# A change to a kernel

A Trainium2 kernel in raw Bass. Each change is traced through the code before it is run; then its result is given, and at the end why.

## The inputs

From the reference program:

~~~python
kernel_name = 'mk_gnn_resnorm_d4_gnn_r16_e42ae9'
~~~

The reference program's inputs, by name, type and shape:

~~~text
x: float32 [6250, 128]
src: int32 [100000]
dst: int32 [100000]
edge_attr_4: float32 [100000, 4]
edge_attr_8: float32 [100000, 8]
node_vec1: float32 [6250, 1]
L0_gnn_w_lin1_s: float32 [32, 32]
L0_gnn_w_lin1_v: float32 [32, 32]
L0_gnn_fc_w1: float32 [8, 64]
L0_gnn_fc_w2: float32 [64, 128]
L0_gnn_w_lin2_s: float32 [64, 32]
L0_gnn_w_lin2_v: float32 [64, 32]
L1_gnn_W0: float32 [128, 256]
L1_gnn_b0: float32 [256]
L1_gnn_W1: float32 [256, 256]
L1_gnn_b1: float32 [256]
L1_gnn_W2: float32 [256, 256]
L1_gnn_b2: float32 [256]
L1_gnn_W3: float32 [256, 128]
L1_gnn_b3: float32 [128]
L1_gnn_a0: float32 [1]
L1_gnn_a1: float32 [1]
L1_gnn_a2: float32 [1]
L1_gnn_g0: float32 [256]
L1_gnn_beta0: float32 [256]
L1_gnn_g1: float32 [256]
L1_gnn_beta1: float32 [256]
L1_gnn_g2: float32 [256]
L1_gnn_beta2: float32 [256]
L2_gnn_W_self: float32 [128, 128]
L2_gnn_b_self: float32 [128]
L2_gnn_W_neigh: float32 [128, 128]
L2_gnn_b_neigh: float32 [128]
L3_gnn_W_src: float32 [128, 128]
L3_gnn_W_dst: float32 [128, 128]
L3_gnn_att_src: float32 [2, 64]
L3_gnn_att_dst: float32 [2, 64]
L3_gnn_bias: float32 [128]
L3_gnn_prelu_w: float32 [128]
~~~

## The kernel

This version passes the check below. Parts that the changes do not touch are left out, as marked.

~~~python
import numpy as np
import concourse.bass as bass
from concourse import mybir
# ... lines 4 to 9 stand in the diff
AX = mybir.AxisListType
P = 128
N = 6250
E = 100000
D = 128
HID = 256
MUL = 32
NT = -(-N // P)
NB = NT + 1
LASTN = N - (NT - 1) * P
TC = -(-E // P)
TAIL = E - (TC - 1) * P
PADKEY = NT * P
G8 = 8
NG = 104
RING = 4
NCH = NG * G8
assert NCH >= (TC * P + NB * (P - 1)) // P
SCG = TC // G8
REST = TC - SCG * G8
PW = 136
EV, SRC, LO = 128, 131, 132
# ... lines 32 to 38 left out
HEADS, CH = 2, 64
# ... lines 40 to 42 left out
        self.sem, self.n = sem, 0
class Steps:
    def __init__(self, eng, count):
        self.eng, self.c, self.turn, self.per, self.k = eng, count, None, 0, 0
    def loop(self, turn, per):
        self.turn, self.per, self.k = turn, per, 0
# ... lines 49 to 61 left out
    def wait(self, but=0):
        self.eng.wait_ge(self.c.sem, self.reached() - but)
class Chip:
    def __init__(self, nc, ctx):
        self.nc, self.ctx = nc, ctx
        sb = self.sb
        self.ps = ctx.enter_context(nc.psum_tensor("ps", [P, 8, 512], F32))
# ... lines 69 to 71 left out
        self.iota = sb("iota", [P, P])
# ... lines 73 to 79 left out
        self.meta = {k: sb(f"meta_{k}", [P, NCH, 2]) for k in ("dst", "src")}
        self.bin_of = {k: sb(f"bin_of_{k}", [1, NCH], I32) for k in ("dst", "src")}
        self.idx = sb("idx", [P, 4, G8], I32)
        self.rows = sb("rows", [P, 2, G8, GW])
        self.hot = sb("hot", [P, 2, G8, P])
        self.pay = sb("pay", [P, 2, G8, PW])
        self.iota_c = self.hot[0:64, 0, :, :].rearrange("p j n -> p (j n)")[:, 0:NCH]
        sem = self.sem
# ... lines 88 to 92 left out
        self.load = sem("load_done")
        self.store = sem("store_done")
# ... lines 95 to 98 left out
        self.mm = sem("chunk_multiplied")
        self.added = sem("chunk_added")
    def sb(self, name, shape, dt=F32):
        return self.ctx.enter_context(self.nc.sbuf_tensor(name, shape, dt))
    def sem(self, name):
        return Count(self.ctx.enter_context(self.nc.semaphore(name)))
    def hold(self, eng, count, value):
        eng.wait_ge(count.sem, value)
        eng.sem_inc(self.held.sem, 1)
def tiles(ap, n, width):
    return ap.rearrange("(n p) f -> p n f", p=P)
def setup(c, A, s):
    nc = c.nc
    with nc.Block() as block:
        @block.gpsimd
        def _(pool):
# ... lines 115 to 119 left out
            pool.affine_select(out=c.ident[:, :], in_=c.ident[:, :], compare_op=ALU.not_equal, fill=1.0,
                               base=0, pattern=[[-1, P]], channel_multiplier=1)
            pool.affine_select(out=c.upper[:, :], in_=c.upper[:, :], compare_op=ALU.is_ge, fill=1.0,
                               base=0, pattern=[[-1, P]], channel_multiplier=1)
            pool.iota(c.iota[:, :], pattern=[[1, P]], base=0, channel_multiplier=0,
                      allow_small_or_imprecise_dtypes=True)
            pool.iota(c.iota_b[:, :], pattern=[[1, NB]], base=0, channel_multiplier=0,
                      allow_small_or_imprecise_dtypes=True)
            pool.iota(c.iota_c[:, :], pattern=[[1, NCH]], base=0, channel_multiplier=0,
                      allow_small_or_imprecise_dtypes=True)
# ... lines 130 to 149 left out
        def _(sp):
            sp.wait_ge(c.dve.sem, 2)
            for k in ("dst", "src"):
                sp.dma_start(s.key[k][:, 0:TC - 1], A[k + "_main"]).then_inc(s.keys_loaded.sem, 16)
                sp.dma_start(s.key[k][0:TAIL, TC - 1:TC], A[k + "_tail"]).then_inc(s.keys_loaded.sem, 16)
            sp.wait_ge(s.keys_loaded.sem, 64)
    c.ready.n = 1
    c.pool.n = 3
def sort_dve(c, s, dve, k, banks):
    key, binf, lof, pos, base = s.key[k], s.binf, s.lof[k], s.pos[k], s.base[k]
    masks, runs = (s.mask, s.mask2), (s.run, s.run2)
    st = Steps(dve, c.dve)
    st(dve.tensor_scalar(s.ki[:, :], key[:, :], 7, None, ALU.arith_shift_right))
    st(dve.tensor_scalar(s.kl[:, :], key[:, :], P - 1, None, ALU.bitwise_and)).wait()
    st(dve.tensor_copy(binf[:, :], s.ki[:, :]))
    st(dve.tensor_copy(lof, s.kl[:, :])).wait()
# ... lines 166 to 177 left out
    st(dve.tensor_scalar(s.ci[:, :], c.ps[:, banks[0], 0:NB], float(P - 1), None, ALU.add)).wait()
    st(dve.tensor_scalar(s.cj[:, :], s.ci[:, :], 7, None, ALU.arith_shift_right)).wait()
    st(dve.tensor_copy(s.nch[:, :], s.cj[:, :])).wait()
    st(dve.tensor_tensor_scan(s.inc[:, :], c.ones[:, 0:NB], s.nch[:, :], 0.0, ALU.mult, ALU.add)).wait()
    st(dve.tensor_tensor(s.exc[:, :], s.inc[:, :], s.nch[:, :], ALU.subtract)).wait()
    dve.sem_inc(s.ended.sem, 1)
    st(dve.tensor_scalar(s.exc[:, :], s.exc[:, :], float(P), -1.0, ALU.mult, ALU.add)).wait()
    st(dve.tensor_tensor(base[:, :], s.exc[:, :], c.ps[:, banks[1], 0:NB], ALU.add)).wait()
    dve.wait_ge(s.turned.sem, s.turned.n + 1)
    st(dve.tensor_copy(s.end_t[0:NB, :], c.ps[0:NB, banks[2], 0:1])).wait()
# ... lines 188 to 190 left out
    half = NCH // 2
    for i, bank in enumerate((banks[3], banks[0])):
        st(dve.tensor_copy(c.bin_of[k][0:1, i * half:(i + 1) * half], c.ps[0:1, bank, 0:half]))
    with dve.Fori(0, NB // 2) as b:
# ... lines 195 to 198 left out
        for i in range(2):
            st.wait(but=1)
            st(dve.tensor_tensor_scan(runs[i], s.one_row[:, :], masks[i], base[:, bass.ds(b * 2 + i, 1)],
                                      ALU.mult, ALU.add))
        for i in range(2):
            c.hold(dve, c.dve, st.reached() - (1 - i))
            st(dve.copy_predicated(pos[:, :], masks[i].bitcast(U32), runs[i]))
    st.end(NB // 2)
    st.wait()
    st(dve.tensor_copy(s.ki[:, :], pos[:, :])).wait()
    st(dve.tensor_scalar(s.kl[:, :], s.ki[:, :], P - 1, None, ALU.bitwise_and))
# ... lines 210 to 216 stand in the diff
    pe.matmul(c.ps[:, banks[1], 0:NB], c.upper[:, :], s.cnt[:, :], start=True, stop=True).then_inc(s.summed.sem, 1)
    pe.wait_ge(s.ended.sem, s.ended.n + 1)
    pe.transpose(c.ps[0:NB, banks[2], 0:P], s.inc[:, :], c.ident[:, :]).then_inc(s.turned.sem, 1)
    pe.wait_ge(s.passed.sem, s.passed.n + 1)
    half = NCH // 2
    for i, bank in enumerate((banks[3], banks[0])):
        last = pe.matmul(c.ps[0:1, bank, 0:half], c.ones[0:NT, 0:1], s.past[0:NT, i * half:(i + 1) * half],
                         start=True, stop=True)
    last.then_inc(s.binned.sem, 1)
# ... lines 226 to 228 left out
def fields(c, s, dve, index, place, of_index, of_place):
    st = Steps(dve, c.dve)
    st(dve.tensor_copy(s.run[:, :], s.key[index][:, :])).wait()
    st(dve.scalar_tensor_tensor(of_index, s.run[:, :], float(PADKEY), s.run[:, :], ALU.is_lt, ALU.mult))
    st(dve.tensor_copy(of_place, s.lof[place])).wait()
def sort_dst(c, A, s):
    nc = c.nc
    with nc.Block() as block:
        @block.vector
        def _(dve):
            sort_dve(c, s, dve, "dst", (4, 5, 6, 7))
            fields(c, s, dve, "src", "dst", s.fld[:, :, 4], s.fld[:, :, 5])
        @block.tensor
        def _(pe):
            sort_pe(c, s, pe, (4, 5, 6, 7))
        @block.sync
        def _(sp):
            sp.dma_start(s.attr[:, 0:TC - 1, :], A["ea4_main"]).then_inc(s.attr_loaded.sem, 16)
            sp.dma_start(s.attr[0:TAIL, TC - 1, :], A["ea4_tail"]).then_inc(s.attr_loaded.sem, 16)
            for dst, src in s.weights:
# ... lines 249 to 255 stand in the diff
            view = s.dst_rows.rearrange("(p j) w -> p (j w)", p=P)
            src = c.pay[:, :, :, :].rearrange("p h g w -> p (h g w)")
            with act.Fori(0, NG // 2) as i:
# ... lines 259 to 265 stand in the diff
    turns = total // per
    for h in range(per):
        body(0, h)
    with eng.Fori(1, turns - (ahead > 0)) as i:
        for h in range(per):
            body(i, h)
    if ahead:
        for h in range(per):
            body(turns - 1, h)
def after(i, h, by=1, per=2):
# ... lines 276 to 278 left out
def first(i):
    return isinstance(i, int) and i == 0
def at(q, per, start, n):
    if isinstance(q, int):
        return slice(q * per + start, q * per + start + n)
    return bass.ds(q * per + start, n)
def scatter_dst(c, A, s):
    nc = c.nc
    m = s.m
    n0 = SCG // 2
    def all_groups(eng, body):
        groups(eng, SCG, lambda i, h: body(i, h, G8))
        body(n0, 0, G8)
        body(n0, 1, REST)
    with nc.Block() as block:
        @block.sync
        def _(sp):
            def load(i, h, n):
                q = 2 * i + h
                width = G8 * P if n == G8 else E - SCG * G8 * P
                if not first(i):
                    sp.wait_ge(m.h_mm.sem, q * 2 - 2 + m.h_mm.n)
                sp.dma_start(s.ea8[:, h, 0:width], A["ea8"][:, at(q, G8 * P, 0, width)]).then_inc(m.ea[h].sem, 16)
            all_groups(sp, load)
        @block.tensor
        def _(pe):
            def mlp(i, h, n):
# ... lines 306 to 313 left out
                for b in range(2):
# ... lines 315 to 317 left out
                    for j in range(min(4, n - 4 * b)):
                        last = pe.matmul(c.ps[:, 2 + b, j * P:(j + 1) * P], s.hid[:, b, j * P:(j + 1) * P],
                                         s.fc2[:, :], start=True, stop=True)
                    last.then_inc(m.w_mm.sem, 1)
            groups(pe, SCG // 2, lambda i, h: mlp(i, h, G8))
            sort_pe(c, s, pe, (4, 5, 6, 7))
            with pe.Fori(SCG // 4, n0) as i:
                mlp(i, 0, G8)
                mlp(i, 1, G8)
            mlp(n0, 0, G8)
            mlp(n0, 1, REST)
# ... lines 329 to 335 stand in the diff
                q = 2 * i + h
                for b in range(2):
                    w = min(512, n * P - 512 * b)
                    act.wait_ge(m.h_mm.sem, q * 2 + (m.h_mm.n + b + 1))
                    if not (first(i) and h == 0):
                        act.wait_ge(m.w_mm.sem, q * 2 + (m.w_mm.n + b - 1))
                    nc.scalar.activation(s.hid[:, b, 0:w], c.ps[0:64, b, 0:w], ACT.Silu).then_inc(m.silu.sem, 1)
                if not first(i):
# ... lines 344 to 346 left out
                for b in range(2):
# ... lines 348 to 352 left out
                    for j in range(k):
                        last = nc.scalar.activation(to[:, j, :, 0, :], w4[:, j, :, 0, :], ACT.Copy,
                                                    scale=s.attr[:, at(q, G8, 4 * b + j, 1), 0])
                    last.then_inc(m.copied.sem, 1)
# ... lines 357 to 360 left out
        def _(pool):
            pool.wait_ge(s.prefilled.sem, s.prefilled.n)
            def send(i, h, n):
                c.hold(pool, m.copied, i * 4 + (h * 2 + m.copied.n + 2))
                for j in range(n):
                    pool.indirect_dma_start(s.dst_rows, bass.IndirectOffsetOnAxis(ap=c.idx[:, h, j:j + 1], axis=0),
                                            c.pay[:, h, j, :], None).then_inc(m.sc[h].sem, 16)
            all_groups(pool, send)
            pool.wait_ge(m.sc[0].sem, m.sc[0].n + 16 * G8 * (n0 + 1))
            pool.wait_ge(m.sc[1].sem, m.sc[1].n + 16 * (G8 * n0 + REST))
    for x in (m.h_mm, m.silu, m.w_mm, m.copied):
        x.n += 2 * (SCG + 1)
    m.ea[0].n += 16 * (n0 + 1)
    m.ea[1].n += 16 * (n0 + 1)
# ... lines 375 to 417 stand in the diff
        skip_runtime_bounds_check_because="the sort makes them from 0 to NB - 1")
    return vals
def one_hot(c, h, places):
    c.nc.vector.tensor_tensor(c.hot[:, h, :, :], c.iota[:, :].unsqueeze(1).broadcast_to([P, G8, P]),
                              places.broadcast_to([P, G8, P]), ALU.is_equal).then_inc(c.hot_ready.sem, 1)
def add_chunk(c, dve, q, j, bin_, width, product):
    dve.wait_ge(c.mm.sem, q * G8 + (c.mm.n + j + 1))
    if not (first(q) and j == 0):
        dve.wait_ge(c.added.sem, q * G8 + (c.added.n + j))
    to = c.acc[:, bass.ds(bin_, 1), 0:width]
    c.nc.vector.tensor_tensor(to, to, product, ALU.add).then_inc(c.added.sem, 1)
def end_pass(c, per=2):
# ... lines 430 to 435 left out
def messages(c, s, table):
# ... lines 437 to 440 left out
    with nc.Block() as block:
        @block.sync
        def _(sp):
            def load(i, r):
                q = RING * i + r
                if not first(i):
                    c.hold(sp, c.mm, q * G8 + (c.mm.n - (RING - 1) * G8))
                    sp.wait_ge(m.kept.sem, q + (m.kept.n - RING + 1))
                sp.dma_start(s.pay4[:, r, :, :], rows3[:, at(q, G8, 0, G8), :]).then_inc(m.pay[r].sem, 16)
            groups(sp, NG, load, per=RING)
        @block.scalar
        def _(act):
            def indices(i, r):
                q = RING * i + r
                act.wait_ge(m.pay[r].sem, i * 16 + (m.pay[r].n + 16))
                if not first(i):
                    act.wait_ge(m.prod.sem, q * 2 + (m.prod.n - 2 * (RING - 1)))
                nc.scalar.activation(c.idx[:, r, :], s.pay4[:, r, :, SRC], ACT.Copy).then_inc(c.idx_ready.sem, 1)
                nc.scalar.activation(c.meta["dst"][:, at(q, G8, 0, G8), :], s.pay4[:, r, :, SRC:SRC + 2],
                                     ACT.Copy).then_inc(m.kept.sem, 1)
            def scaled(i, r):
# ... lines 462 to 464 left out
                act.wait_ge(m.pay[r].sem, i * 16 + (m.pay[r].n + 16))
                if not (first(i) and r < 2):
                    act.wait_ge(m.prod.sem, q * 2 + (m.prod.n - 2))
                for j in range(G8):
                    w13 = s.pay4[:, r, j, 0:P].rearrange("p (t u) -> p t u", t=4)[:, 1:4:2, :]
                    for a in range(3):
                        last = nc.scalar.activation(s.wev[:, r % 2, j, a, :, :], w13, ACT.Copy,
                                                    scale=s.pay4[:, r, j, EV + a:EV + a + 1])
# ... lines 473 to 478 left out
        def _(pool):
            groups(pool, NG, ring_gather(c, pool, table, D), per=RING)
        @block.vector
        def _(dve):
            def hot(i, r):
# ... lines 484 to 516 left out
            def reduce(i, r):
                q = RING * i + r
                bins = load_bins(c, mybir.EngineType.DVE, "dst", q)
# ... lines 520 to 535 left out
        def _(pe):
            def product(i, r):
                q = RING * i + r
                pe.wait_ge(c.hot_ready.sem, q + (c.hot_ready.n + 1))
                for j in range(G8):
                    if j % 4 == 0:
                        pe.wait_ge(m.prod.sem, q * 2 + (m.prod.n + j // 4 + 1))
                    if not (first(i) and r == 0):
                        pe.wait_ge(c.added.sem, q * G8 + (c.added.n + j - G8 + 1))
# ... lines 545 to 556 left out
def ring_indices(c, act, k, used, per):
    def body(i, r):
        q = RING * i + r
        if not first(i):
            act.wait_ge(used.sem, q * per + (used.n - (RING - 1) * per))
        c.nc.scalar.activation(c.idx[:, r, :], c.meta[k][:, at(q, G8, 0, G8), 0], ACT.Copy).then_inc(c.idx_ready.sem, 1)
    return body
def ring_gather(c, pool, table, width):
    def body(i, r):
        c.hold(pool, c.idx_ready, i * RING + (r + c.idx_ready.n + 1))
        for j in range(G8):
            pool.indirect_dma_start(ring_rows(c, r, width)[:, j, :], None, table,
                                    bass.IndirectOffsetOnAxis(ap=c.idx[:, r, j:j + 1], axis=0)
                                    ).then_inc(c.gathered[r].sem, 16)
    return body
def copy_indices(c, act, k):
    def body(i, h):
        q = 2 * i + h
        if not first(i):
            act.wait_ge(c.mm.sem, q * G8 + (c.mm.n - G8))
        c.nc.scalar.activation(c.idx[:, h, :], c.meta[k][:, at(q, G8, 0, G8), 0], ACT.Copy).then_inc(c.idx_ready.sem, 1)
    return body
def gather_rows(c, pool, table, to):
    def body(i, h):
        c.hold(pool, c.idx_ready, i * 2 + (h + c.idx_ready.n + 1))
        for j in range(G8):
            pool.indirect_dma_start(to(h, j), None, table,
# ... lines 584 to 600 stand in the diff
                    dve.wait_ge(c.mm.sem, q * G8 + (c.mm.n - G8))
# ... lines 602 to 611 stand in the diff
                pe.wait_ge(c.hot_ready.sem, q + (c.hot_ready.n + 1))
# ... lines 613 to 622 stand in the diff
    def tiles_of(eng, body):
        body(0)
        with eng.Fori(1, NB // 2 - 1) as i:
            body(i)
        body(NB // 2 - 1)
    last_ = lambda i: isinstance(i, int) and i == NB // 2 - 1
    with nc.Block() as block:
        @block.scalar
        def _(act):
            def fill(k, slot, free):
                if free:
                    act.wait_ge(m.turned.sem, k + (m.turned.n - 1))
                feed(k, slot).then_inc(m.fed.sem, 1)
            def body(i):
# ... lines 637 to 639 left out
                for slot in range(2):
# ... lines 641 to 644 left out
                    nc.scalar.activation(s.ut[0:part_width, slot, 0:parts * P], c.ps[0:part_width, slot, 0:parts * P],
                                         ACT.Copy).then_inc(m.back.sem, 1)
# ... lines 647 to 650 left out
        def _(pe):
            def turn(k, slot, free):
# ... lines 653 to 655 left out
                for a in range(parts):
                    last = pe.transpose(c.ps[0:part_width, slot, a * P:(a + 1) * P],
                                        s.u[:, slot, a * part_width:(a + 1) * part_width], c.ident[:, :])
                last.then_inc(m.turned.sem, 1)
            def body(i):
                if first(i):
                    turn(0, 0, False)
                for slot in range(2):
                    k = 2 * i + slot
                    if not (last_(i) and slot == 1):
                        turn(k + 1, 1 - slot, not (first(i) and slot == 0))
                    pe.wait_ge(m.back.sem, k + (m.back.n + 1))
# ... lines 668 to 674 stand in the diff
        @block.vector
        def _(dve):
            st = Steps(dve, c.dve)
            def body(i):
                st.loop(i, 2 * steps)
# ... lines 680 to 686 stand in the diff
    for x in (m.fed, m.turned, m.back, m.multiplied, m.taken):
        x.n += NB
def one(k):
    return slice(k, k + 1) if isinstance(k, int) else bass.ds(k, 1)
def stats(c, s, st, k, ap):
    c.hold(st.eng, st.c, st.reached())
    return c.nc.vector.bn_stats(s.st6[:, one(k), :].rearrange("p a b -> p (a b)"), ap)
def moments(c, s, dve, width):
    v, st = c.nc.vector, Steps(dve, c.dve)
# ... lines 696 to 699 left out
    st(v.tensor_tensor(var, ve, vo, ALU.add)).wait()
    st(v.tensor_scalar(mean, mean, 0.5, None, ALU.mult))
    st(v.tensor_tensor(mo, mo, mo, ALU.mult))
    st(v.tensor_scalar(var, var, 1.0 / width, None, ALU.mult)).wait()
# ... lines 704 to 710 left out
def root(c, s, to, src, bias, width=None):
    nc = c.nc
    m = s.m
    with nc.Block() as block:
        @block.scalar
        def _(act):
            if width:
                act.wait_ge(m.moments.sem, m.moments.n + 1)
            nc.scalar.activation(to, src, ACT.Sqrt, bias=bias).then_inc(m.rooted.sem, 1)
        @block.vector
        def _(dve):
            if width:
                moments(c, s, dve, width)
                dve.wait_ge(c.dve.sem, c.dve.n)
                dve.sem_inc(m.moments.sem, 1)
            dve.wait_ge(m.rooted.sem, m.rooted.n + 1)
            Steps(dve, c.dve)(nc.vector.reciprocal(to, to))
    m.rooted.n += 1
    m.moments.n += bool(width)
def normalise(c, s, self_term=False, clear=False, table=None, out=None):
    nc = c.nc
    root(c, s, c.rstd[:, :], c.mv[:, :, 1], c.eps[:, 0:1], D)
    with nc.Block() as block:
        @block.vector
        def _(dve):
            st = Steps(dve, c.dve)
            for g in range(NSEG):
                x = seg(c.x, g)
                st(nc.vector.tensor_tensor(x, x, spread(seg(c.mv, g)[:, :, 0], D), ALU.subtract)).wait()
                last = nc.vector.tensor_tensor(x, x, spread(seg(c.rstd, g), D), ALU.mult)
                if self_term:
                    st(last).wait()
                    last = nc.vector.tensor_tensor(seg(c.acc, g)[:, :, 0:D], x, spread(seg(c.dinv, g), D), ALU.mult)
                last.then_inc(s.m.part.sem, 1)
            if clear:
                nc.vector.memset(c.acc[:, :, :], 0.0)
        @block.sync
        def _(sp):
            for g in range(NSEG):
                sp.wait_ge(s.m.part.sem, s.m.part.n + g + 1)
                src = seg(c.acc, g)[:, :, 0:D] if self_term else seg(c.x, g)
# ... lines 752 to 767 left out
        def _(sp):
            for g in range(NSEG):
                sp.dma_start(tiles(table, NB, width)[:, g * SEGT:(g + 1) * SEGT, :], seg(src, g)).then_inc(c.store.sem, 16)
            sp.wait_ge(c.store.sem, c.store.n + 16 * NSEG)
    c.store.n += 16 * NSEG
def clear_acc(c, value=0.0):
# ... lines 774 to 776 left out
        def _(dve):
            Steps(dve, c.dve)(nc.vector.memset(c.acc[:, :, :], value))
# ... lines 779 to 809 left out
        def _(pool):
            for g in range(NSEG):
                a = seg(c.acc, g)[:, :, 0:HID]
                pool.wait_ge(m.centred.sem, m.centred.n + g + 1)
                pool.tensor_tensor(a, a, over(gain[:, :], SEGT), ALU.mult).then_inc(c.pool.sem, 1)
                pool.wait_ge(c.pool.sem, c.pool.n + g + 1)
                pool.tensor_tensor(a, a, over(shift[:, :], SEGT), ALU.add).then_inc(m.shifted.sem, 1)
        @block.scalar
        def _(act):
            for g in range(NSEG):
                act.wait_ge(m.cut.sem, m.cut.n + g + 1)
                e = s.ex[:, g % 2, :, :]
                nc.scalar.activation(e, e, ACT.Exp).then_inc(m.powered.sem, 1)
        @block.sync
        def _(sp):
            if table is not None:
                for g in range(NSEG):
                    sp.wait_ge(m.part.sem, m.part.n + g + 1)
                    sp.dma_start(tiles(table, NB, HID)[:, g * SEGT:(g + 1) * SEGT, :],
                                 seg(c.acc, g)[:, :, 0:HID]).then_inc(c.store.sem, 16)
                sp.wait_ge(c.store.sem, c.store.n + 16 * NSEG)
# ... lines 831 to 846 left out
        def _(dve):
            st = Steps(dve, c.dve)
            for g in range(NSEG):
                a, x = seg(c.acc, g)[:, :, 0:D], seg(c.x, g)
                st(nc.vector.tensor_tensor(a, a, spread(seg(c.dinv, g), D), ALU.mult))
                st(nc.vector.tensor_tensor(x, x, over(s.b3[:, :], SEGT), ALU.add)).wait()
                st(nc.vector.tensor_tensor(x, x, a, ALU.add))
            st.wait()
            tile_stats(c, s, dve, st)
def add_gat(c, s):
    nc = c.nc
    with nc.Block() as block:
        @block.vector
        def _(dve):
            st = Steps(dve, c.dve)
            two = lambda ap: ap.rearrange("p n (h u) -> p n h u", h=HEADS)
            sums = two(c.acc[:, :, 0:D + HEADS])
# ... lines 864 to 894 left out
    half = NCH // 2
# ... lines 896 to 899 left out
            st(nc.vector.tensor_copy(s.bin_row[0:1, :], c.bin_of["dst"][:, :])).wait()
# ... lines 901 to 911 left out
        def _(pe):
            pe.wait_ge(s.m.fed.sem, s.m.fed.n + 1)
            for i in range(2):
                last = pe.matmul(c.ps[:, i, 0:half], c.ones[0:1, :], s.bin_row[0:1, i * half:(i + 1) * half],
                                 start=True, stop=True)
            last.then_inc(s.m.turned.sem, 1)
    s.m.fed.n += 1
    s.m.turned.n += 1
def attend(c, s, table):
    nc = c.nc
    m = s.m
    HW = CH + 1
    width = HEADS * HW
# ... lines 925 to 927 left out
    with nc.Block() as block:
# ... lines 929 to 978 left out
        def _(pool):
            groups(pool, NG, ring_gather(c, pool, table, width), per=RING)
        @block.vector
        def _(dve):
# ... lines 983 to 996 left out
            def node_scores(i, r):
                q = RING * i + r
                bins = load_bins(c, mybir.EngineType.DVE, "dst", q)
# ... lines 1000 to 1025 left out
            def weigh(i, r):
# ... lines 1027 to 1030 left out
                z, rows = s.z[:, :, :], heads(ring_rows(c, r, width))
# ... lines 1032 to 1042 left out
            def add(q, r, j, bin_):
# ... lines 1044 to 1053 left out
            def body(i, r):
# ... lines 1055 to 1065 left out
                bins = load_bins(c, mybir.EngineType.DVE, "dst", q)
# ... lines 1067 to 1081 left out
        def _(pe):
            def turn(i, r, j):
# ... lines 1084 to 1088 left out
                last = pe.transpose(c.ps[:, 2 + j // 4, (j % 4) * P:(j % 4 + 1) * P], hot_of(r)[:, j, :],
# ... lines 1090 to 1092 left out
            def flip(i, r):
                q = RING * i + r
                for b in range(4):
# ... lines 1096 to 1098 left out
                    for k in range(2 * HEADS):
                        last = pe.transpose(c.ps[:, b % 2, k * P:(k + 1) * P], s.hot_v[:, 2 * b + k // 2, k % 2, :],
                                            c.ident[:, :])
                    last.then_inc(m.flipped.sem, 1)
            def look_up(i, r):
                q = RING * i + r
                pe.wait_ge(m.maxed.sem, q + (m.maxed.n + 1))
                for b in range(2):
                    pe.wait_ge(m.back.sem, q * 2 + (m.back.n + b + 1))
                    for j in range(4 * b, 4 * b + 4):
                        last = pe.matmul(c.ps[:, 4, 4 * j:4 * j + 4], s.hot_t[:, j, :], s.nt8[:, j, :],
                                         start=True, stop=True)
                last.then_inc(m.looked.sem, 1)
            def product(i, r):
# ... lines 1113 to 1116 left out
                for j in range(G8):
                    before = j - 3 if j >= 3 else (-2, -1, -3)[j]
# ... lines 1119 to 1141 left out
def prepare_weights(c, s):
    nc = c.nc
    v = nc.vector
    with nc.Block() as block:
        @block.sync
        def _(sp):
            sp.wait_ge(c.store.sem, c.store.n)
        @block.scalar
        def _(act):
            act.wait_ge(c.load.sem, c.load.n)
            nc.scalar.activation(s.sig[:, :], s.sig[:, :], ACT.Exp, scale=-1.0).then_inc(s.m.rooted.sem, 1)
        @block.vector
        def _(dve):
            st = Steps(dve, c.dve)
            dve.wait_ge(c.load.sem, c.load.n)
# ... lines 1157 to 1159 left out
            scale = 0.25 * (2 * MUL) ** -0.5
# ... lines 1161 to 1164 left out
            st(v.tensor_tensor(s.attw[:, 1, :], s.wdst[:, :], s.att[:, 1, :], ALU.mult)).wait()
# ... lines 1166 to 1168 left out
            st(v.tensor_scalar(s.sig[:, :], s.sig[:, :], 1.0, None, ALU.add)).wait()
# ... lines 1170 to 1179 left out
def gnn(nc, A, out, upto=None):
    with ExitStack() as ctx:
        c = Chip(nc, ctx)
        s = Scratch()
        sb = c.sb
        flat = c.acc[:, :, :].rearrange("p n w -> p (n w)")
        at_ = [0]
        def lay(width, dt=F32):
            a = flat[:, at_[0]:at_[0] + width]
            at_[0] += width
            return a if dt is F32 else a.bitcast(dt)
        s.key = {k: lay(TC, I32) for k in ("dst", "src")}
        s.lof = {k: lay(TC) for k in ("dst", "src")}
        s.pos = {k: lay(TC) for k in ("dst", "src")}
        s.binf, s.mask, s.run, s.one_row = (lay(TC) for _ in range(4))
# ... lines 1195 to 1201 stand in the diff
            "p (r j w) -> p r j w", r=4, j=G8)
        s.cnt, s.nch, s.inc, s.exc = (sb(n, [P, NB]) for n in ("bin_count", "bin_chunks", "bin_end", "bin_start"))
        s.ci, s.cj = (sb(n, [P, NB], I32) for n in ("bin_count_i", "bin_chunks_i"))
# ... lines 1205 to 1211 stand in the diff
            "p (g n w) -> p g n w", g=2, n=SEGT)
        s.hot_t = s.prod[:, :, :, :].rearrange("p j a n -> p (j a n)")[:, 0:G8 * P].rearrange("p (j n) -> p j n", j=G8)
        s.ea8 = s.hot_v[0:8, :, :, :].rearrange("p j a n -> p (j a n)")[:, 0:2 * G8 * P].rearrange(
            "p (h n) -> p h n", h=2)
        s.hid = s.prod[0:64, :, :, :].rearrange("p j a n -> p (j a n)")[:, 0:1024].rearrange("p (b n) -> p b n", b=2)
        s.wt = c.pay[:, 0, :, 0:D + HEADS]
        s.z = c.pay[:, 1, :, 0:HEADS]
        s.u = sb("u", [P, 2, HID])
        s.dot = s.u[:, :, :].rearrange("p a n -> p (a n)")[:, 0:4 * 3 * MUL].rearrange(
            "p (j a u) -> p j a u", j=4, a=3)
        s.wev = s.hot_v[:, :, :, :].rearrange("p j a n -> p (j a n)").rearrange(
            "p (h j a t u) -> p h j a t u", h=2, j=G8, a=3, t=2)
        s.ut = sb("ut", [P, 2, 4 * P])
# ... lines 1225 to 1230 stand in the diff
        s.drop = sb("drop", [P, G8, HEADS])
        s.factor = sb("factor", [P, 2, G8, HEADS])
        s.nt8 = sb("nt8", [P, G8, 2 * HEADS])
        s.mask8 = s.prod[:, :, :, :].rearrange("p j a n -> p (j a n)")[:, G8 * P:2 * G8 * P].rearrange(
# ... lines 1235 to 1273 left out
        for i in range(3):
            s.weights += [(s.lin1[MUL + i:P:3, MUL * (i + 1):MUL * (i + 2)], A["L0_gnn_w_lin1_v"]),
                          (s.b[i][:, :], each(A[f"L1_gnn_b{i}"])), (s.gain[i][:, :], each(A[f"L1_gnn_g{i}"])),
# ... lines 1277 to 1283 stand in the diff
        t6 = dram("table_gat", (NB * P, D + HEADS))
        s.prefilled = c.sem("rows_prefilled")
        s.attr_loaded = c.sem("edge_vectors_loaded")
# ... lines 1287 to 1293 left out
        m.copied = c.sem("payload_ready")
        m.masked = c.sem("masks_ready")
        m.flipped = c.sem("masked_scores_turned")
# ... lines 1297 to 1303 stand in the diff
        m.fed = c.sem("tile_fed")
        m.turned = c.sem("tile_turned")
        m.back = c.sem("turned_tile_back")
        m.multiplied = c.sem("tile_multiplied")
        m.taken = c.sem("tile_taken")
# ... lines 1309 to 1315 left out
        m.reduced = c.sem("scores_reduced")
        m.looked = c.sem("node_scores_looked_up")
        m.scored = c.sem("edge_scores_ready")
# ... lines 1319 to 1325 stand in the diff
    nc = c.nc
    t0, t1, t2, t3, t4, t5, t6 = tables
    ps, acc, x = c.ps, c.acc, c.x
# ... lines 1329 to 1331 left out
    def dump():
        with nc.Block() as block:
            @block.sync
            def _(sp):
                sp.dma_start(tiles(out[0:(NT - 1) * P, :], 0, 0), x[:, 0:NT - 1, :]).then_inc(c.store.sem, 16)
                sp.dma_start(out[(NT - 1) * P:N, :], x[0:LASTN, NT - 1, :]).then_inc(c.store.sem, 16)
                sp.wait_ge(c.store.sem, c.store.n + 32)
    setup(c, A, s)
# ... lines 1340 to 1346 stand in the diff
        return v.tensor_copy(flat(acc[:, one(k), 0:D]), ps[:, bank, 0:D])
    node_product(c, s, feed_x, 1, P, [(0, s.lin1[:, :], 0, D, True, True)], 0, take_rows)
    write_table(c, acc[:, :, 0:D], t0, D)
    with nc.Block() as block:
        @block.vector
        def _(dve):
            v.memset(acc[:, :, :], 0.0)
            Steps(dve, c.dve)(v.memset(s.prod[:, :, :, :], 1.0))
# ... lines 1355 to 1371 left out
    def feed_scaled(width):
        def feed(k, slot):
            return nc.scalar.activation(s.u[:, slot, 0:width], flat(acc[:, one(k), 0:width]), ACT.Copy,
                                        scale=c.dinv[:, one(k)])
        return feed
    def take_conv(l):
        def take(st, k, bank):
            y = flat(acc[:, one(k), 0:HID])
# ... lines 1380 to 1390 stand in the diff
    def feed_acc(k, slot):
        return nc.scalar.activation(s.u[:, slot, :], flat(acc[:, one(k), 0:HID]), ACT.Copy)
    node_product(c, s, feed_acc, 2, P, [(a, s.w3[:, a * D:(a + 1) * D], 0, D, a == 0, a == 1) for a in range(2)],
                 0, take_rows)
    write_table(c, acc[:, :, 0:D], t4, D)
    aggregate(c, "dst", t4, D, D)
    add_gcn(c, s)
    normalise(c, s, table=t5, clear=True)
# ... lines 1399 to 1402 left out
        def _(dve):
            Steps(dve, c.dve)(v.memset(c.rows[:, :, :, D:D + 1], 1.0))
# ... lines 1405 to 1407 left out
        def _(dve):
            st = Steps(dve, c.dve)
            st(v.tensor_scalar(s.has[:, :], acc[:, :, D], 0.0, None, ALU.is_gt))
            st(v.tensor_scalar(s.rcnt[:, :], acc[:, :, D], 1.0, None, ALU.max)).wait()
            st(v.reciprocal(s.rcnt[:, :], s.rcnt[:, :]))
# ... lines 1413 to 1415 left out
    def take_mean(st, k, bank):
        t, y = s.ex[:, 0, 0, 0:D], flat(x[:, one(k), :])
        st(v.scalar_tensor_tensor(t, s.bneigh[:, :], s.has[:, one(k)], ps[:, bank, 0:D], ALU.mult, ALU.add)).wait()
        st(v.tensor_tensor(t, t, s.bself[:, :], ALU.add)).wait()
# ... lines 1420 to 1423 left out
    normalise(c, s, table=t5)
# ... lines 1425 to 1465 left out
~~~

## The check

Each version is built for the chip and then run in the instruction-level simulator with its race detector on. The run must end, and the outputs must be finite and agree with the reference within bounds. A version can fail by a data race, a semaphore race, a deadlock, NaN or inf, wrong values, a read of memory that it has not written, or a refusal by the build. The simulator fills memory that was never written with NaN and refuses most reads of bytes that still belong to an earlier tile. The race detector takes semaphore waits and drains, with what follows from them, as order. Queue order serves between TensorE's matmuls and transposes, except in the row-tile case below; on another engine it does not order a compute instruction's write after an earlier compute instruction's read, whatever the distance. It also counts as data races, when nothing orders them, two engines on one PSUM bank and 32-partition quadrant, reads included; two matmuls from different row tiles of one tiling mode into one bank and quadrant; and two Pool instructions in which different Q7 cores both read or both write the same 16 partitions, the cores being counted from each operand's start partition. A wait on an engine's compute instruction covers its earlier compute instructions. Most reads of SBUF or PSUM bytes last written under another tensor's name are refused, padding included.

## Change 1, to the kernel above

~~~diff
--- before.py
+++ after.py
@@ -4,6 +4,7 @@
 from contextlib import ExitStack
 F32 = mybir.dt.float32
 I32 = mybir.dt.int32
+F16 = mybir.dt.float16
 U32 = mybir.dt.uint32
 ALU = mybir.AluOpType
 ACT = mybir.ActivationFunctionType
@@ -210,7 +211,8 @@
     st(dve.tensor_scalar(s.kh[:, :], s.ki[:, :], 7, None, ALU.arith_shift_right)).wait()
     st(dve.tensor_copy(s.run[:, :], s.kl[:, :]))
     st(dve.tensor_copy(s.mask[:, :], s.kh[:, :])).wait()
-    st(dve.scalar_tensor_tensor(pos[:, :], s.run[:, :], float(NCH), s.mask[:, :], ALU.mult, ALU.add)).wait()
+    st(dve.scalar_tensor_tensor(pos[:, :], s.run[:, :], float(NCH if k == "dst" else 1024), s.mask[:, :],
+                                ALU.mult, ALU.add)).wait()
 def sort_pe(c, s, pe, banks):
     pe.wait_ge(s.counted.sem, s.counted.n + 1)
     pe.matmul(c.ps[:, banks[0], 0:NB], c.ones[:, :], s.cnt[:, :], start=True, stop=True)
@@ -249,7 +251,6 @@
                 sp.dma_start(dst, src).then_inc(c.load.sem, 16)
             sp.dma_start(c.x[:, 0:NT - 1, :], tiles(A["x"][0:(NT - 1) * P, :], NT - 1, D)).then_inc(c.load.sem, 16)
             sp.dma_start(c.x[0:LASTN, NT - 1, :], A["x"][(NT - 1) * P:N, :]).then_inc(c.load.sem, 16)
-            sp.dma_start(s.src_rows.rearrange("(p j) w -> p j w", p=P), c.meta["src"][:, :, :]).then_inc(c.store.sem, 16)
         @block.scalar
         def _(act):
             width = 2 * G8 * PW
@@ -259,7 +260,6 @@
                 act.dma_start(view[:, bass.ds(i * width, width)], src).then_inc(s.prefilled.sem, 16)
     end_sort(s)
     c.load.n += 16 * (len(s.weights) + 2)
-    c.store.n += 16
     s.prefilled.n += 16 * (NG // 2)
     s.attr_loaded.n += 32
 def groups(eng, total, body, ahead=0, per=2):
@@ -329,7 +329,10 @@
         @block.vector
         def _(dve):
             sort_dve(c, s, dve, "src", (4, 5, 6, 7))
-            fields(c, s, dve, "dst", "src", s.fsrc[:, :, 0], s.fsrc[:, :, 1])
+            st = Steps(dve, c.dve)
+            st(dve.tensor_copy(s.run[:, :], s.key["dst"][:, :])).wait()
+            st(dve.scalar_tensor_tensor(s.vsrc, s.run[:, :], 256.0, s.lof["src"], ALU.mult, ALU.add)).wait()
+            st(dve.tensor_scalar(s.vsrc, s.vsrc, 1.0, None, ALU.add))
         @block.scalar
         def _(act):
             def payload(i, h, n):
@@ -375,43 +378,39 @@
     end_sort(s)
     m.sc[0].n += 16 * G8 * (n0 + 1)
     m.sc[1].n += 16 * (G8 * n0 + REST)
-def scatter_src(c, s):
-    nc = c.nc
-    m = s.m
-    n0 = SCG // 2
-    def all_groups(eng, body):
-        groups(eng, SCG, lambda i, h: body(i, h, G8))
-        body(n0, 0, G8)
-        body(n0, 1, REST)
-    with nc.Block() as block:
-        @block.scalar
-        def _(act):
-            def payload(i, h, n):
-                q = 2 * i + h
-                if not first(i):
-                    act.wait_ge(m.ss[h].sem, i * (16 * G8) + m.ss[h].n)
-                nc.scalar.activation(c.idx[:, h, 0:n], s.pos["src"][:, at(q, G8, 0, n)], ACT.Copy)
-                nc.scalar.activation(s.small[:, h, 0:n, :], s.fsrc[:, at(q, G8, 0, n), :],
-                                     ACT.Copy).then_inc(m.small.sem, 1)
-            all_groups(act, payload)
+def keep_src(c, s):
+    nc = c.nc
+    with nc.Block() as block:
+        @block.vector
+        def _(dve):
+            st = Steps(dve, c.dve)
+            st(dve.tensor_copy(s.kept_place, s.pos["src"]))
+            st(dve.tensor_copy(s.kept_value, s.vsrc))
+def split_src(c, s, dve):
+    st = Steps(dve, c.dve)
+    st(dve.memset(s.columns[:, :, TC:NCH], 0.0))
+    for i, kept in enumerate((s.kept_place, s.kept_value)):
+        st(dve.tensor_copy(s.col_i, kept)).wait()
+        st(dve.tensor_scalar(s.col_h, s.col_i, 10, None, ALU.arith_shift_right)).wait()
+        st(dve.tensor_scalar(s.col_i, s.col_i, 1023, None, ALU.bitwise_and)).wait()
+        st(dve.tensor_copy(s.columns[:, 2 * i, 0:TC], s.col_h))
+        st(dve.tensor_copy(s.columns[:, 2 * i + 1, 0:TC], s.col_i)).wait()
+def ranges(c, s):
+    with c.nc.Block() as block:
         @block.gpsimd
         def _(pool):
-            def send(i, h, n):
-                c.hold(pool, m.small, i * 2 + (h + m.small.n + 1))
-                for j in range(n):
-                    pool.indirect_dma_start(s.src_rows, bass.IndirectOffsetOnAxis(ap=c.idx[:, h, j:j + 1], axis=0),
-                                            s.small[:, h, j, :], None).then_inc(m.ss[h].sem, 16)
-            all_groups(pool, send)
-        @block.sync
-        def _(sp):
-            sp.wait_ge(m.ss[0].sem, m.ss[0].n + 16 * G8 * (n0 + 1))
-            sp.wait_ge(m.ss[1].sem, m.ss[1].n + 16 * (G8 * n0 + REST))
-            sp.dma_start(c.meta["src"][:, :, :], s.src_rows.rearrange("(p j) w -> p j w", p=P)).then_inc(c.load.sem, 16)
-            sp.wait_ge(c.load.sem, c.load.n + 16)
-    m.small.n += SCG + 1
-    m.ss[0].n += 16 * G8 * (n0 + 1)
-    m.ss[1].n += 16 * (G8 * n0 + REST)
-    c.load.n += 16
+            pool.iota(s.wide, pattern=[[1, NCH]], base=0, channel_multiplier=0,
+                      allow_small_or_imprecise_dtypes=True)
+            pool.iota(s.narrow, pattern=[[1, P]], base=0, channel_multiplier=0,
+                      allow_small_or_imprecise_dtypes=True)
+def join_src(c, s, dve):
+    v, st = c.nc.vector, Steps(dve, c.dve)
+    st(v.tensor_copy(s.sum_i, s.sums[:, 1, :])).wait()
+    st(v.tensor_scalar(s.sum_h, s.sum_i, 8, None, ALU.arith_shift_right))
+    st(v.tensor_scalar(s.sum_i, s.sum_i, 255, None, ALU.bitwise_and)).wait()
+    st(v.tensor_copy(s.sums[:, 1, :], s.sum_h))
+    st(v.tensor_scalar(c.meta["src"][:, :, 1], s.sum_i, -1.0, None, ALU.add)).wait()
+    st(v.scalar_tensor_tensor(c.meta["src"][:, :, 0], s.sums[:, 0, :], 4.0, s.sums[:, 1, :], ALU.mult, ALU.add))
 def load_bins(c, eng, k, q):
     _, vals = c.nc.values_load_multi_w_load_instructions(
         c.bin_of[k][0:1, at(q, G8, 0, G8)], engines=[eng], min_val=0, max_val=NB - 1,
@@ -584,17 +583,56 @@
                                     bass.IndirectOffsetOnAxis(ap=c.idx[:, h, j:j + 1], axis=0)
                                     ).then_inc(c.gathered[h].sem, 16)
     return body
-def aggregate(c, k, table, width, used):
-    nc = c.nc
+def slot_of(c, j, used):
+    return c.ps[:, j // 2, (j % 2) * HID:(j % 2) * HID + used]
+def aggregate(c, k, table, width, used, s=None, columns=(0, 0), before=None):
+    nc = c.nc
+    n0, per = columns
+    half = NCH // 2
+    m = s.m if s else None
+    step = G8 // per if per else 0
+    last_ = n0 + per * NG == NCH
     with nc.Block() as block:
         @block.scalar
         def _(act):
-            groups(act, NG, copy_indices(c, act, k))
+            copy = copy_indices(c, act, k)
+            def value(q, j):
+                t = q * per + j
+                act.wait_ge(m.column.sem, t + (m.column.n + 1))
+                if not (first(q) and j < 4):
+                    act.wait_ge(m.placed.sem, t + (m.placed.n - 3))
+                for i in range(2):
+                    last = nc.scalar.activation(s.row_val[:, j % 4, i, :], s.row_hot[:, j % 4, :], ACT.Copy,
+                                                scale=s.columns[:, 2 + i, at(q, per, n0 + j, 1)])
+                last.then_inc(m.valued.sem, 1)
+            def body(i, h):
+                q = 2 * i + h
+                copy(i, h)
+                for j in range(per):
+                    value(q, j)
+            groups(act, NG, body)
+            if per and last_:
+                act.wait_ge(m.placed.sem, m.placed.n + NG * per)
+                for i in range(2):
+                    for b in range(2):
+                        last = nc.scalar.activation(s.sums[:, i, b * half:(b + 1) * half],
+                                                    c.ps[:, 4 + 2 * i + b, 0:half], ACT.Copy)
+                last.then_inc(m.evicted.sem, 1)
         @block.gpsimd
         def _(pool):
             groups(pool, NG, gather_rows(c, pool, table, lambda h, j: c.rows[:, h, j, 0:width]))
         @block.vector
         def _(dve):
+            if before:
+                before(dve)
+            def column(q, j):
+                t = q * per + j
+                if not (first(q) and j < 4):
+                    dve.wait_ge(m.placed.sem, t + (m.placed.n - 3))
+                nc.vector.tensor_scalar(s.col_hot[:, j % 4, :], s.wide, s.columns[:, 1, at(q, per, n0 + j, 1)], None,
+                                        ALU.is_equal)
+                nc.vector.tensor_scalar(s.row_hot[:, j % 4, :], s.narrow, s.columns[:, 0, at(q, per, n0 + j, 1)], None,
+                                        ALU.is_equal).then_inc(m.column.sem, 1)
             def reduce(i, h):
                 q = 2 * i + h
                 if not first(i):
@@ -602,10 +640,21 @@
                 one_hot(c, h, c.meta[k][:, at(q, G8, 0, G8), 1:2])
                 bins = load_bins(c, mybir.EngineType.DVE, k, q)
                 for j in range(G8):
-                    add_chunk(c, dve, q, j, bins[j], used, c.ps[:, j:j + 1, 0:used])
+                    if per and j % step == 0:
+                        column(q, j // step)
+                    add_chunk(c, dve, q, j, bins[j], used, slot_of(c, j, used).unsqueeze(1))
             groups(dve, NG, reduce)
         @block.tensor
         def _(pe):
+            def place(q, j):
+                t = q * per + j
+                pe.wait_ge(m.valued.sem, t + (m.valued.n + 1))
+                opens = first(q) and j == 0 and n0 == 0
+                for i in range(2):
+                    for b in range(2):
+                        last = pe.matmul(c.ps[:, 4 + 2 * i + b, 0:half], s.row_val[:, j % 4, i, :],
+                                         s.col_hot[:, j % 4, b * half:(b + 1) * half], start=opens, stop=True)
+                last.then_inc(m.placed.sem, 1)
             def product(i, h):
                 q = 2 * i + h
                 pe.wait_ge(c.gathered[h].sem, i * (16 * G8) + (c.gathered[h].n + 16 * G8))
@@ -613,10 +662,16 @@
                 for j in range(G8):
                     if not (first(i) and h == 0):
                         pe.wait_ge(c.added.sem, q * G8 + (c.added.n + j - G8 + 1))
-                    pe.matmul(c.ps[:, j, 0:used], c.hot[:, h, j, :], c.rows[:, h, j, 0:used],
+                    pe.matmul(slot_of(c, j, used), c.hot[:, h, j, :], c.rows[:, h, j, 0:used],
                               start=True, stop=True).then_inc(c.mm.sem, 1)
+                    if per and j % step == step - 1:
+                        place(q, j // step)
             groups(pe, NG, product)
     end_pass(c)
+    if per:
+        for x in (m.column, m.valued, m.placed):
+            x.n += NG * per
+        m.evicted.n += last_
 def node_product(c, s, feed, parts, part_width, products, steps, take):
     nc = c.nc
     m = s.m
@@ -668,7 +723,7 @@
                     if not first(i):
                         pe.wait_ge(m.taken.sem, k + (m.taken.n - 1))
                     for a, w, lo, hi, start, stop in products:
-                        last = pe.matmul(c.ps[:, 4 + slot, lo:hi], s.ut[0:part_width, slot, a * P:(a + 1) * P], w,
+                        last = pe.matmul(c.ps[:, 2 + slot, lo:hi], s.ut[0:part_width, slot, a * P:(a + 1) * P], w,
                                          start=start, stop=stop)
                     last.then_inc(m.multiplied.sem, 1)
             tiles_of(pe, body)
@@ -680,7 +735,7 @@
                 for slot in range(2):
                     k = 2 * i + slot
                     dve.wait_ge(m.multiplied.sem, k + (m.multiplied.n + 1))
-                    take(st, k, 4 + slot).then_inc(m.taken.sem, 1)
+                    take(st, k, 2 + slot).then_inc(m.taken.sem, 1)
                 assert st.k == st.per, (st.k, st.per)
             tiles_of(dve, body)
             st.end(NB // 2)
@@ -1195,7 +1250,7 @@
         s.ki = lay(TC, I32)
         s.mask2, s.run2 = lay(TC), lay(TC)
         s.kl, s.kh = s.mask2.bitcast(I32), s.run2.bitcast(I32)
-        s.fsrc = lay(2 * TC).rearrange("p (t w) -> p t w", w=2)
+        s.vsrc = lay(TC)
         s.fld = sb("fld", [P, TC, 6])
         s.attr = s.fld[:, :, 0:4]
         s.pay4 = s.fld[:, :, :].rearrange("p t w -> p (t w)")[:, 0:4 * G8 * PW].rearrange(
@@ -1205,7 +1260,6 @@
         s.base = {k: sb(f"base_{k}", [P, NB]) for k in ("dst", "src")}
         s.end_t = sb("end_t", [64, 1])
         s.past = c.hot[0:64, 1, :, :].rearrange("p j n -> p (j n)")[:, 0:NCH]
-        s.small = sb("small", [P, 2, G8, 2])
         s.hot_v = sb("hot_v", [P, G8, 3, P])
         s.prod = sb("prod", [P, G8, 4, 2 * MUL + 1])
         s.ex = s.hot_v[:, :, :, :].rearrange("p j a n -> p (j a n)")[:, 0:2 * SEGT * HID].rearrange(
@@ -1225,6 +1279,20 @@
         s.st6 = sb("st6", [P, NB, 6])
         fld = s.fld[:, :, :].rearrange("p t w -> p (t w)")
         s.new_bin, s.bin_all, s.bin_row = (fld[:, i * NCH:(i + 1) * NCH] for i in range(3))
+        kept = c.pay[:, :, :, :].rearrange("p h j w -> p (h j w)")
+        s.kept_place, s.kept_value = (kept[:, i * TC:(i + 1) * TC] for i in range(2))
+        s.columns = fld[:, 0:4 * NCH].rearrange("p (k t) -> p k t", k=4)
+        s.sums = fld[:, 0:2 * NCH].rearrange("p (k t) -> p k t", k=2)
+        s.sum_i, s.sum_h = (fld[:, i * NCH:(i + 1) * NCH].bitcast(I32) for i in (2, 3))
+        s.wide = fld[:, 4 * NCH:4 * NCH + NCH // 2].bitcast(F16)
+        s.narrow = fld[:, 4 * NCH + NCH // 2:4 * NCH + NCH // 2 + P // 2].bitcast(F16)
+        free = s.prod[:, :, :, :].rearrange("p j a n -> p (j a n)")
+        s.col_i, s.col_h = (free[:, i * TC:(i + 1) * TC].bitcast(I32) for i in range(2))
+        s.col_hot = free[:, 0:4 * NCH // 2].bitcast(F16).rearrange("p (r t) -> p r t", r=4)
+        s.row_hot = s.u[:, :, :].rearrange("p a n -> p (a n)")[:, 0:4 * P // 2].bitcast(F16).rearrange(
+            "p (r n) -> p r n", r=4)
+        s.row_val = s.ut[:, :, :].rearrange("p a n -> p (a n)")[:, 0:4 * P].bitcast(F16).rearrange(
+            "p (r k n) -> p r k n", r=4, k=2)
         s.hot_more = fld[:, NCH:NCH + 2 * G8 * P].rearrange("p (h j n) -> p h j n", h=2, j=G8)
         s.top = sb("top", [P, 2, G8 + 1, HEADS])
         s.ou = sb("ou", [P, 2, G8, HEADS])
@@ -1277,7 +1345,6 @@
                           (s.shift[i][:, :], each(A[f"L1_gnn_beta{i}"])), (s.sig[:, i:i + 1], each(A[f"L1_gnn_a{i}"]))]
         dram = lambda name, shape: nc.dram_tensor(name, shape, F32, kind="Internal").ap()
         s.dst_rows = dram("dst_rows", (NCH * P, PW))
-        s.src_rows = dram("src_rows", (NCH * P, 2))
         t0, t1 = dram("table_lin1", (NB * P, D)), dram("table_gcn0", (NB * P, D))
         t2, t3 = dram("table_gcn1", (NB * P, HID)), dram("table_gcn2", (NB * P, HID))
         t4, t5 = dram("table_gcn3", (NB * P, D)), dram("table_mean", (NB * P, D))
@@ -1297,7 +1364,10 @@
         m.maxed = c.sem("running_maxima_ready")
         m.factored = c.sem("factors_ready")
         m.dotted = c.sem("vectors_multiplied")
-        m.small = c.sem("small_rows_ready")
+        m.column = c.sem("column_one_hots_ready")
+        m.valued = c.sem("column_values_ready")
+        m.placed = c.sem("column_placed")
+        m.evicted = c.sem("sums_evicted")
         m.kept = c.sem("small_fields_kept")
         m.prod = c.sem("tensor_products_ready")
         m.scaled = c.sem("scaled_ready")
@@ -1319,7 +1389,6 @@
         m.weighted = c.sem("rows_weighted")
         m.ea = [c.sem(f"edge_scalars_loaded_{h}") for h in range(2)]
         m.sc = [c.sem(f"rows_scattered_{h}") for h in range(2)]
-        m.ss = [c.sem(f"small_rows_scattered_{h}") for h in range(2)]
         m.pay = [c.sem(f"payload_loaded_{r}") for r in range(4)]
         run(c, A, s, out, (t0, t1, t2, t3, t4, t5, t6), upto)
 def run(c, A, s, out, tables, upto):
@@ -1340,7 +1409,7 @@
     sort_dst(c, A, s)
     prepare_weights(c, s)
     scatter_dst(c, A, s)
-    scatter_src(c, s)
+    keep_src(c, s)
     def feed_x(k, slot):
         return nc.scalar.activation(s.u[:, slot, 0:D], flat(x[:, one(k), :]), ACT.Copy)
     def take_rows(st, k, bank):
@@ -1380,11 +1449,15 @@
             st(v.tensor_tensor(y, ps[:, bank, 0:HID], s.b[l][:, :], ALU.add))
             return stats(c, s, st, k, y)
         return take
-    aggregate(c, "dst", t1, D, D)
+    ranges(c, s)
+    aggregate(c, "dst", t1, D, D, s, (0, G8 // 2), lambda dve: split_src(c, s, dve))
     node_product(c, s, feed_scaled(D), 1, P, [(0, s.w[0][:, :], 0, HID, True, True)], 1, take_conv(0))
     conv_norm(c, s, 0, t2)
     for l, tin, tout in ((1, t2, t3), (2, t3, None)):
-        aggregate(c, "dst", tin, HID, HID)
+        if l == 1:
+            aggregate(c, "dst", tin, HID, HID, s, (NCH // 2, G8 // 2))
+        else:
+            aggregate(c, "dst", tin, HID, HID, before=lambda dve: join_src(c, s, dve))
         node_product(c, s, feed_scaled(HID), 2, P,
                      [(a, s.w[l][:, a * HID:(a + 1) * HID], 0, HID, a == 0, a == 1) for a in range(2)], 1, take_conv(l))
         conv_norm(c, s, l, tout)
~~~

### Trace

1. The hunks in order.
- Adds the alias `F16`.
- `sort_dve`: the src multiplier in `pos` becomes 1024.
- `sort_dst`: the DMA from `c.meta["src"]` to `src_rows` goes, with its `c.store` count of 16.
- `scatter_dst` vector block: `fields` for src becomes `s.vsrc`.
- `scatter_src` goes. `keep_src`, `split_src`, `ranges` and `join_src` come in.
- `aggregate`: chunk outputs move from bank `j` to `slot_of` (banks 0 to 3, two per bank). One-hot "place" matmuls go to banks 4 to 7, with `m.column`, `m.valued`, `m.placed` and `m.evicted`.
- `node_product`: product banks 4, 5 become 2, 3.
- Layout: `vsrc`, `kept_*`, `columns`, `sums`, `wide`, `narrow`, `col_hot`, `row_hot` and `row_val` are views of existing tensors; `small` and `src_rows` go.
- `run`: calls `keep_src`, `ranges` and the new aggregate arguments.

2. Encoding of the place. TC = 782, NCH = 832. With 1024, `pos` is partition*1024 + chunk, at most 127*1024 + 831 = 130879, exact in fp32. `split_src` shifts by 10 to get the partition and masks 1023 to get the chunk. This agrees with the old row index p*NCH + chunk.

3. Encoding of the value. `vsrc` = dst*256 + place + 1. For a pad edge dst = 6272, so at most 6272*256 + 128 = 1605760, below 2^24. The high part is at most 1568 and the low part at most 1023, both exact in fp16. `join_src` gives high*4 + (low >> 8) = dst and (low & 255) - 1 = place. An unused slot sums to 0, giving index 0 and place -1, which matches no column. A pad now names row 6272 instead of 0. That row lies inside a table of 50*128 = 6400 rows, and pads with src key 6272 land in bin 49, past node 6249. Values hold.

4. Do the kept copies survive? `keep_src` writes 2*782 = 1564 columns of `c.pay`, which has 2176. The scatter has finished there, because the pool waits for both `m.sc` totals. The printed parts of `messages` use `pay4`, `wev`, `idx` and `meta`, not `c.pay`; its left-out lines are not judged.

5. Sizes of the views. `fld` has 782*6 = 4692 columns; `columns` ends at 3328, `wide` at 3744, `narrow` at 3808. `prod` has 8*4*65 = 2080; `col_hot` takes 1664 and `col_i`/`col_h` 1564. `row_hot` takes 256 of the 512 of `u`, `row_val` 512 of the 1024 of `ut`. All fit.

6. Are the views written before reading? `ranges` writes `wide` and `narrow` in a block before the aggregate. `split_src` memsets columns 782 to 831 of all four rows and fills 0 to 781; each step that needs a result follows `.wait()`. `col_hot` overlays `col_i`, but the last step of the split is waited for. The reads are covered, all under the same tensors' names.

7. Ring of four. per = 4, step = 2. t = 0 to 3 run free. For q = 1, j = 0, t = 4 and the wait is `m.placed` at 1, so slot 0's earlier matmuls are done. At the middle q = 50, j = 2, t = 202 waits for 199, which means t = 198 placed. At the last, q = 103, j = 3, t = 415 waits for 412. The Scalar engine waits `m.column` at t + 1 and PE waits `m.valued` at t + 1, so `col_hot` is ordered to PE through both. Closed.

8. Could this ring deadlock? DVE issues `column` before `add_chunk` j = 0. PE does j = 0 and j = 1, then `place(q, 0)`, which needs only that column. DVE's later column needs only t - 4 placed. No cycle.

9. Accumulation in banks 4 to 7. `opens` is true only for q = 0, j = 0, n0 = 0, once per bank. The second pass (n0 = 416) does not clear. `node_product` between them uses banks 0, 1 and 2, 3, so the sums stay. Columns 0..415 and 416..831 cover NCH, and `last_` holds for the second pass. The eviction waits for `m.placed` at 416 more.

10. Is the half-bank chunk slot ordered? `slot_of` gives j = 0 bank 0 columns 0.., and j = 1 bank 0 columns 256... PE in `product` waits before chunk j on `c.added.n + j - G8 + 1 + q*G8`, that is, on chunk j of the previous group, and for q = 0 and 1 partly on nothing: in the `first(i) and h == 0` case the wait is absent.

11. Trip q = 0. PE issues matmul j = 0 to bank 0, raising `c.mm` to 1. It then issues matmul j = 1 to bank 0, with no wait between, and `place` comes only after j = 1. DVE in `add_chunk` waits `c.mm` at 1, then reads `product`, bank 0 columns 0 to 127, all 128 partitions. The write of j = 1 and the read of j = 0 are in bank 0 on the same four quadrants, and nothing orders them.

12. Does a later trip close it? q = 50, j = 1: PE waits `c.added` at 400 + 1 - 7 = 394, which is chunk (49, 1). DVE's read of (50, 0) raises `added` to 401. So PE may write (50, 1) while DVE reads (50, 0). The same holds for j = 2, 3 in bank 1 and on to bank 3, in every call of `aggregate`. Before the change each chunk had its own bank, and the `added` wait of the same j closed that bank.

13. Would disjoint columns excuse it? No: the Trainium skill's PSUM page says that a TensorE write against a VectorE read on one bank and quadrant collides, disjoint columns included. The check also counts it.

14. Can the build refuse first? The new operands are fp16 SBUF inputs to matmuls with an fp32 PSUM output of 416 columns, inside one bank, and fp32 [P, 1] scalars; the Pool iotas write SBUF only. Nothing printed is illegal.

15. Weighing: the encoding, views and ring hold. Steps 10 to 12 leave PE and DVE unordered on one bank and quadrant from the first group of the first aggregate, by missing waits and not by chance of schedule. The forecast is a data race of the PSUM bank kind.

Verdict before the run: it fails with a data race (chance of passing: 4 in 100).

### Result

The version failed with a data race.

~~~text
PsumBankConflict: PSUM bank conflict (core 0): DVE READ(ps) and the earlier PE WRITE(ps) both use PSUM bank 0, partitions 0-31, and nothing orders them: the earlier instruction is PE instruction #2322 and engine DVE is only synchronized with PE instructions through #2321.
Prior Instruction I-5382 :  PE Matmult out=[dt.float32@ps_set+256:[[4096, 128], [1, 128]]] in=[dt.float32@rows_set+260:[[4160, 128], [1, 128]], dt.float32@hot_set+128:[[2048, 128], [1, 128]]] start_tensor_calc=True stop_tensor_calc=True tile_size=(128, 128) tile_position=(0, 0)  update:S[chunk_multiplied]++1
Current Instruction I-4806 : DVE TensorTensor out=[dt.float32@acc_set:R[DVE_tmp_4811][[13000, 128], [1, 128]]] in=[dt.float32@acc_set:R[DVE_tmp_4811][[13000, 128], [1, 128]], dt.float32@ps_set:[[4096, 128], [1, 128]]] op=AluOpType.add  update:S[chunk_added]++1
~~~

## Why change 1 failed

Another version passed the same check. Against the failing version:

~~~diff
--- before.py
+++ after.py
@@ -583,14 +583,13 @@
                                     bass.IndirectOffsetOnAxis(ap=c.idx[:, h, j:j + 1], axis=0)
                                     ).then_inc(c.gathered[h].sem, 16)
     return body
-def slot_of(c, j, used):
-    return c.ps[:, j // 2, (j % 2) * HID:(j % 2) * HID + used]
 def aggregate(c, k, table, width, used, s=None, columns=(0, 0), before=None):
     nc = c.nc
     n0, per = columns
     half = NCH // 2
     m = s.m if s else None
     step = G8 // per if per else 0
+    ahead = 4 if per else G8
     last_ = n0 + per * NG == NCH
     with nc.Block() as block:
         @block.scalar
@@ -642,7 +641,7 @@
                 for j in range(G8):
                     if per and j % step == 0:
                         column(q, j // step)
-                    add_chunk(c, dve, q, j, bins[j], used, slot_of(c, j, used).unsqueeze(1))
+                    add_chunk(c, dve, q, j, bins[j], used, c.ps[:, j % ahead:j % ahead + 1, 0:used])
             groups(dve, NG, reduce)
         @block.tensor
         def _(pe):
@@ -650,23 +649,24 @@
                 t = q * per + j
                 pe.wait_ge(m.valued.sem, t + (m.valued.n + 1))
                 opens = first(q) and j == 0 and n0 == 0
+                ends = last_ and isinstance(q, int) and q == NG - 1 and j == per - 1
                 for i in range(2):
                     for b in range(2):
                         last = pe.matmul(c.ps[:, 4 + 2 * i + b, 0:half], s.row_val[:, j % 4, i, :],
-                                         s.col_hot[:, j % 4, b * half:(b + 1) * half], start=opens, stop=True)
+                                         s.col_hot[:, j % 4, b * half:(b + 1) * half], start=opens, stop=ends)
                 last.then_inc(m.placed.sem, 1)
             def product(i, h):
                 q = 2 * i + h
                 pe.wait_ge(c.gathered[h].sem, i * (16 * G8) + (c.gathered[h].n + 16 * G8))
                 pe.wait_ge(c.hot_ready.sem, q + (c.hot_ready.n + 1))
                 for j in range(G8):
-                    if not (first(i) and h == 0):
-                        pe.wait_ge(c.added.sem, q * G8 + (c.added.n + j - G8 + 1))
-                    pe.matmul(slot_of(c, j, used), c.hot[:, h, j, :], c.rows[:, h, j, 0:used],
+                    if not (first(q) and j < ahead):
+                        pe.wait_ge(c.added.sem, q * G8 + (c.added.n + j - ahead + 1))
+                    pe.matmul(c.ps[:, j % ahead, 0:used], c.hot[:, h, j, :], c.rows[:, h, j, 0:used],
                               start=True, stop=True).then_inc(c.mm.sem, 1)
                     if per and j % step == step - 1:
                         place(q, j // step)
-            groups(pe, NG, product)
+            groups(pe, NG, product, ahead=last_)
     end_pass(c)
     if per:
         for x in (m.column, m.valued, m.placed):
~~~

`slot_of` puts chunks j and j + 1 of an even j into one bank: `c.ps[:, j // 2, (j % 2) * HID:...]`. PE issues the chunk 0 matmul, then the chunk 1 matmul. The wait on `c.added` is absent for q = 0 and later covers only the chunk eight earlier. DVE's `add_chunk` waits for `c.mm` to reach chunk 0 only, then reads bank 0 while chunk 1 may be writing it.

The message fits. `ps_set+256`, `rows_set+260` and `hot_set+128` are h = 0, j = 1; the DVE operand `ps_set` at offset 0 is j = 0. DVE is synchronised through #2321, one short of #2322. That this is the first trip is likely.

The repair reads and writes `c.ps[:, j % ahead, ...]`, one bank per chunk, and PE waits `c.added` for `j - ahead + 1`. A bank is rewritten only after its chunk was added, so this cures the conflict. With `per` at 0, `ahead` is 8, the original scheme.

The deciding rule is in the check, and the Trainium skill's PSUM page agrees: a TensorE write and a VectorE read on one bank and quadrant collide even at disjoint columns. It reports error 1004 and mostly wrong data for colliding reads, so a collision on a chip would spoil the result.

The trace in hindsight. Steps 10 to 13 decided it; 11 named the pair that the message shows.

Step 10 is false in "for q = 0 and 1 partly on nothing". `first(i) and h == 0` is true only at q = 0; at q = 1 PE waits for `c.added.n + j + 1`. The other numbers recount correctly.

Step 9 leaned on left-out lines, since most of `conv_norm` between the two passes is not printed. Step 4 left the unprinted part of `messages` open.

The run stopped at the conflict, before any output was compared, so the encoding, the ring and the accumulation were not tested to their end in this version. The passing version keeps the encoding and the ring, which supports them in the simulator; it changes the stop flags of the accumulation.

To carry over. When a change packs several matmul outputs of a pipelined loop into one PSUM bank and quadrant, check that each write is ordered against the other engine's reads of every output there, not only of its own columns.
